# A change to a kernel

A Trainium2 kernel in raw Bass. Each change is traced through the code before it is run; then its result is given, and at the end why.

## The inputs

From the reference program:

~~~python
kernel_name = 'mk_prb_d2_jaxref_r8_78e25d'
~~~

The reference program's inputs, by name, type and shape:

~~~text
L0_attn_x: float32 [8, 256, 256]
L0_attn_Wq: float32 [256, 256]
L0_attn_Wk: float32 [256, 256]
L0_attn_Wv: float32 [256, 256]
L0_attn_Wo: float32 [256, 256]
L0_ffn_gate_w: float32 [8, 256]
L0_ffn_shared_wg: float32 [352, 256]
L0_ffn_shared_wu: float32 [352, 256]
L0_ffn_shared_wd: float32 [256, 352]
L0_ffn_exp_wg: float32 [8, 176, 256]
L0_ffn_exp_wu: float32 [8, 176, 256]
L0_ffn_exp_wd: float32 [8, 256, 176]
L1_attn_W_d_q: float32 [85, 256]
L1_attn_b_d_q: float32 [85]
L1_attn_q_norm_g: float32 [85]
L1_attn_q_norm_b: float32 [85]
L1_attn_W_u_q: float32 [256, 85]
L1_attn_b_u_q: float32 [256]
L1_attn_W_d_kv: float32 [136, 256]
L1_attn_b_d_kv: float32 [136]
L1_attn_kv_norm_g: float32 [128]
L1_attn_kv_norm_b: float32 [128]
L1_attn_W_u_kv: float32 [384, 128]
L1_attn_b_u_kv: float32 [384]
L1_attn_W_o: float32 [256, 256]
L1_attn_b_o: float32 [256]
L1_ffn_gate_W_packed: int32 [2048, 128]
L1_ffn_gate_scales: float32 [2048, 8]
L1_ffn_up_W_packed: int32 [2048, 128]
L1_ffn_up_scales: float32 [2048, 8]
L1_ffn_down_W_packed: int32 [256, 1024]
L1_ffn_down_scales: float32 [256, 64]
~~~

## The kernel

This version passes the check below. Parts that the changes do not touch are left out, as marked.

~~~python
from contextlib import ExitStack
import concourse.bass as bass
from concourse import mybir
F32 = mybir.dt.float32
F32R = mybir.dt.float32r
BF16 = mybir.dt.bfloat16
F16 = mybir.dt.float16
I32 = mybir.dt.int32
U16 = mybir.dt.uint16
U32 = mybir.dt.uint32
ALU = mybir.AluOpType
ACT = mybir.ActivationFunctionType
AX = mybir.AxisListType
P = 128
D = 256
# ... lines 16 to 18 left out
NT = 512
G = TOKENS // NT
EPS = 1e-5
E_FF, N_EXP, SH_FF = 176, 8, 352
T0 = 3
ST_M = [128, 128, SH_FF - 256]
SU_W = SH_FF + N_EXP
HALVES, HG = 2, 2
TT = HG * NT // P
TILES = 23
PAIRS = (TILES + 1) // 2
# ... lines 30 to 49 left out
O_QKV = 3 * KD * D
# ... lines 51 to 60 left out
R_COLS = R_START + 24
ROUTE_STEPS = 31
ROUND = float(2 ** 23 + P - 1)
# ... lines 64 to 68 left out
A_O = A_UKV + 2 * D
WA_COLS = A_O + KD * D
# ... lines 71 to 76 stand in the diff
W4_AT = dict(zip((8, 10, 12, 14, 16, 18, 20, 22, 24, 26, 30, 32, 34, 36, 38, 40, 42, 44), range(6, 2 * NQ)))
W4_ORDER = (6, 7, 8, 0, 1, 9, 10, 11, 4, 5, 2, 3)
# ... lines 79 to 81 left out
def transformer_blocks(nc, xT, xtok, w0, wa, turn_w, biasc, biasv, cols, spread_c, bo, ones_c, ident_c, identb_c,
                       mask_c, ones_rows, route_c, qs4, x1s, w4s, xs0, xs1, ys0, ys1, out):
    ctx = ExitStack()
    with ctx:
        def sb(name, shape, dt, where=ctx):
            return where.enter_context(nc.sbuf_tensor(name, shape, dt))
        def sem(name):
            return ctx.enter_context(nc.semaphore(name))
        wh = sb("wh", [P, W0_COLS], F32R)
# ... lines 91 to 98 left out
        ones = sb("ones", [P, P], F32)
        epsb = sb("epsb", [P, 1], F32)
        identf = sb("identf", [P, P], F32)
        slot = sb("slot", [P, HALVES, 2, TT], I32)
        share = sb("share", [P, HALVES, 2, TT], F32)
        w_at = sb("w_at", [1, HALVES, 24], I32)
# ... lines 105 to 110 left out
        cy = ExitStack()
        yl = sb("yl", [P, KD, SEQ], F32R, cy)
# ... lines 113 to 119 stand in the diff
        xl = sb("xl", [P, KD, NT], F32R)
        act = sb("act", [P, 2, NT], F32)
# ... lines 122 to 129 left out
        c0 = ExitStack()
        cl = ExitStack()
        late = sb("late", [P, 2 * O_QKV], F32, cl)
        cl.close()
        wqh = sb("wqh", [P, O_QKV], F32R, c0)
        wql = sb("wql", [P, O_QKV], F32R, c0)
        unit = sb("unit", [P, 1], F32, c0)
        rc = sb("rc", [P, R_COLS], F32, c0)
        bx = sb("bx", [P, 4, 6], F32, c0)
        mvx = sb("mvx", [P, G, 4, 2], F32, c0)
        sdx = sb("sdx", [P, G + 1, 4], F32, c0)
        rsx = sb("rsx", [P, G, 4], F32, c0)
# ... lines 142 to 148 stand in the diff
        cv = ExitStack()
        hth = sb("hth", [P, 2, D], F32R, cv)
        htl = sb("htl", [P, 2, D], F32R, cv)
        cv.close()
        vs = sb("vs", [P, 2, NT], F32, c0)
# ... lines 154 to 156 left out
        ws = sb("ws", [P, 2, 2, QW], I32, c0)
# ... lines 158 to 208 left out
        pv = ctx.enter_context(nc.psum_tensor("pv", [P, NT], F32))
# ... lines 210 to 216 left out
        s_whi = sem("weights_hi")
# ... lines 218 to 226 left out
            sem, ("v_scaled", "kv", "kv_summed", "vhat", "vhat_hi", "vhat_split"))
        s_oproj = sem("vhat_used")
# ... lines 229 to 235 stand in the diff
                  "expert_down", "expert_rows"))
        s_yd = [sem(f"expert_rows_out{i}") for i in range(2)]
# ... lines 238 to 240 left out
        s_gu, s_act, s_h, s_hh, s_hl, s_dn = map(
# ... lines 242 to 252 left out
        s_qkv, s_vb, s_turnw, s_spread = map(sem, ("qkv", "v_biased", "rotary_in_weights", "spread_ready"))
# ... lines 254 to 281 left out
            return token_rows(g)[:, i, :]
        def logit_part(u):
# ... lines 284 to 294 stand in the diff
            return 2 * ((t + 1) % 2)
        def back_rows(c):
# ... lines 297 to 303 left out
        def turned_in(q):
# ... lines 305 to 307 left out
            if q == TILES - 2:
                return PAIRS
# ... lines 310 to 312 left out
        def pair_of(q):
            return PAIRS * (q // TILES) + q % TILES // 2
        def pair_tiles(pp):
# ... lines 316 to 322 stand in the diff
            if pp == HALVES * PAIRS - 1:
                return xn[:, 2:2 + pair_tiles(pp), :]
            b = 2 * (pp % 2)
            return rows_out[:, b:b + pair_tiles(pp), :]
        def pair_rows(dram, pp):
            a = 2 * (pp % PAIRS)
            return dram[a * P:(a + pair_tiles(pp)) * P, :].rearrange("(t p) d -> p t d", p=P)
# ... lines 330 to 374 left out
        def _(sp):
# ... lines 376 to 409 left out
            def rows_load(pp):
                h = pp // PAIRS
# ... lines 412 to 422 stand in the diff
            def clear(h):
                rows = xs_d[h].rearrange("(t p) d -> p t d", p=P)
                sp.dma_start(rows, yg[:, 0, :].unsqueeze(1).to_broadcast([P, TILES, D])).then_inc(s_fill[h], 16)
# ... lines 426 to 433 left out
            sp.dma_start(identf[:, :], ident_c).then_inc(s_ident, 16)
# ... lines 435 to 470 left out
            rows_load(0)
            rows_load(1)
# ... lines 473 to 481 stand in the diff
                    w4_out(4 + q // 7)
# ... lines 483 to 498 left out
            sp.wait_ge(s_ey, HALVES * TILES)
            for done in s_yd:
                sp.wait_ge(done, 16 * PAIRS)
# ... lines 502 to 538 left out
        def _(pe):
# ... lines 540 to 560 left out
            def back(c):
                pe.wait_ge(s_cw, c + 1)
                if c == 0:
                    pe.wait_ge(s_rt, ROUTE_STEPS * HALVES)
# ... lines 565 to 577 left out
            def turn_tokens(g):
# ... lines 579 to 583 left out
                for k in range(KD):
                    for i in range(4):
                        mm = pe.transpose(acc[:, k, i * P:(i + 1) * P], tokens(g, i)[:, k * P:(k + 1) * P], identf[:, :])
                    mm.then_inc(s_xt, 1)
# ... lines 588 to 594 stand in the diff
                                      identf[ST_M[2]:ST_M[2] + N_EXP, ST_M[2]:ST_M[2] + N_EXP])
                mm.then_inc(s_lg, 1)
            def counts(h):
                pe.wait_ge(s_rt, ROUTE_STEPS * h + 12)
# ... lines 599 to 606 stand in the diff
                if g and m == 0 and j != 1:
                    pe.wait_ge(s_h, T0 * g - (j == 0))
                if m == 1 and j == 1:
                    pe.wait_ge(s_vs, 2 * g + 1)
                if m == 1 and j == 2:
                    pe.wait_ge(s_kv, 2 * g + 1)
                xi, xo = x_parts(g)
                for k in range(KD):
                    if m == 0 and j == 0:
                        pe.wait_ge(s_xl0, KD * g + k + 1)
                    s = w0k(which * KD * D, D, k, m * P, (m + 1) * P)
                    mm = prod(ring[bank[m]][:, :], (wqh[:, s], wql[:, s]), xi[:, k, :], xo[:, k, :], k == 0, k == KD - 1)
                mm.then_inc(done, 1)
            def shared(g, t):
# ... lines 621 to 638 left out
                mm.then_inc(s_gu, 1)
# ... lines 640 to 651 left out
            def attn_out(g):
                pe.wait_ge(s_vhl, 2 * g + 2)
                pe.wait_ge(s_xl0, KD * min(g + 2, G))
                for m in range(KD):
                    for k in range(KD):
                        s = w0k(O_O, D, k, m * P, (m + 1) * P)
# ... lines 658 to 664 stand in the diff
                    pe.wait_ge(s_h, T0 * G)
# ... lines 666 to 672 stand in the diff
                                     max_val=(N_EXP - 1) * E_COLS)
            def expert_in(q, at):
# ... lines 675 to 687 left out
            def turn_gated(q):
# ... lines 689 to 693 left out
                for c in range(2):
                    mm = pe.transpose(turned_bank(q)[:, c * P:(c + 1) * P],
                                      gates[:, 2 + q % 2, c * E_CH:(c + 1) * E_CH], identf[:, :])
                mm.then_inc(s_eth, 1)
            def expert_out(q, at):
# ... lines 699 to 705 stand in the diff
                for c in range(2):
                    tok = slice(c * P, (c + 1) * P)
                    gi, go = hth[0:E_CH, q % 2, tok], htl[0:E_CH, q % 2, tok]
                    cols = bass.ds(at + (O_E + 4 * E_FF + c * D), D)
                    pe.matmul(o, gi, wh[0:E_CH, cols], start=c == 0, stop=False, skip_group_check=True)
                    pe.matmul(o, gi, wl[0:E_CH, cols], start=False, stop=False, skip_group_check=True)
                    mm = pe.matmul(o, go, wh[0:E_CH, cols], start=False, stop=c == 1, skip_group_check=True)
# ... lines 713 to 732 left out
            for g in range(G):
# ... lines 734 to 748 left out
                shared(g, 2)
                attn_out(g)
# ... lines 751 to 762 stand in the diff
                shared_down(g, 2)
            at = [None] * HALVES * TILES
            pe.wait_ge(s_rt, ROUTE_STEPS)
            at[0] = expert_at(0)
            for q in range(HALVES * TILES):
                expert_in(q, at[q])
                if q == HALVES * TILES - 1:
# ... lines 770 to 773 left out
                if q + 1 < HALVES * TILES:
                    if q + 1 == TILES:
                        pe.wait_ge(s_rt, ROUTE_STEPS * HALVES)
# ... lines 777 to 809 left out
            def up_k(nb):
# ... lines 811 to 813 left out
                for m in range(KD):
                    s = slice(A_UKV + m * P, A_UKV + (m + 1) * P)
                    o = ring[2][:, m * SEQ:(m + 1) * SEQ]
                    for part in (cth, ctl):
                        pe.matmul(o, spread[0:D_QR, :], part[0:D_QR, 0, :], start=part is cth, stop=False,
                                  skip_group_check=True)
# ... lines 820 to 831 left out
            def scores(nb, *fills):
                for j in fills:
# ... lines 834 to 847 left out
                    for n, h in enumerate(heads):
                        o = ring[j % 2][:, n * width:(n + 1) * width]
                        pe.matmul(o, qT[0:SLOT, h, i * P:(i + 1) * P], kT[0:SLOT, h, 0:width], start=True, stop=False,
                                  skip_group_check=True)
                        mm = pe.matmul(o[:, i * P:(i + 1) * P], ident[:, :], maskq[:, :], start=False, stop=True,
                                       skip_group_check=True)
# ... lines 854 to 861 left out
            def probs(nb, *fills):
                for f in fills:
                    if f == 0:
                        pe.wait_ge(s_ones, 16)
                        pe.wait_ge(s_md, 32 * (nb + 1))
                        pe.wait_ge(s_mx, 12 * nb + 12)
                    if f >= 2:
                        pe.wait_ge(s_e, 12 * nb + f - 1)
                    hg, part = f // 3, f % 3
                    kt = 0 if part < 2 else 1
                    heads = range(4 * hg + 2 * part, 4 * hg + 2 * part + 2) if kt == 0 else \
                        range(4 * hg, 4 * hg + 4)
                    width = SEQ - kt * P
                    for n, h in enumerate(heads):
                        o = ring[f % 2][:, n * width:(n + 1) * width]
                        pe.matmul(o, kT[0:SLOT + 2, h, kt * P:(kt + 1) * P], qT[0:SLOT + 2, h, kt * P:SEQ], start=True,
                                  stop=False, skip_group_check=True)
                        mm = pe.matmul(o[:, 0:P], ident[:, :], maskk[:, :], start=False, stop=True,
                                       skip_group_check=True)
                    mm.then_inc(s_sT, 1)
            def values(nb, hg):
# ... lines 883 to 893 left out
                for i in range(2):
                    for hn in range(4):
                        o = bank[:, (4 * i + hn) * 51:(4 * i + hn + 1) * 51]
                        for kt in range(i + 1):
# ... lines 898 to 902 left out
                            pe.matmul(o, ph[:, slot, col:col + P], vv, start=kt == 0, stop=False,
                                      skip_group_check=True)
                            mm = pe.matmul(o, pl[:, slot, col:col + P], vv, start=False, stop=kt == i,
                                           skip_group_check=True)
# ... lines 907 to 930 left out
            for g in range(G):
                b0, b1 = 2 * g, 2 * g + 1
                def gate1(t):
                    n = T0 * G + g * T1 + t
                    if g == 0 and t == 0:
                        pe.wait_ge(s_w4, 2 * (step_of(5) + 1))
                    elif g == 0 and t % 4 == 0:
                        pe.wait_ge(s_w4in[t // 4 - 1], 32)
                    if g == 0 and t == 4:
                        pe.wait_ge(s_w4, 4 * NQ)
                    if g == 0 and t == 0:
                        pe.wait_ge(s_yo, HALVES * PAIRS - 1)
                    if t == 9:
                        pe.wait_ge(s_vb, b1 + 1)
                    elif t == 15 and g < G - 1:
                        pe.wait_ge(s_std, g + 2)
                    elif not second_gate(t):
                        pe.wait_ge(s_act, n - second_gate(t - 1))
                    half1(g, t, 0).then_inc(s_gate, 1)
                def up1(t):
                    n = T0 * G + g * T1 + t
                    pe.wait_ge(s_h, n)
                    if g == 0 and t == 0:
                        pe.wait_ge(s_yo, HALVES * PAIRS)
                    half1(g, t, 1).then_inc(s_gu, 1)
                def down1(t):
                    if t == 0:
                        pe.wait_ge(s_res, G + g)
                    down(T0 * G + g * T1 + t, down_at(t), P, t == T1 - 1, t == 0)
                gate1(0)
                up1(0)
                turn_latents(b0)
                gate1(1)
# ... lines 964 to 973 stand in the diff
                latents(b1)
                down1(2)
# ... lines 976 to 979 left out
                gate1(4)
                scores(b0, 2, 3)
                up1(4)
# ... lines 983 to 989 left out
                gate1(5)
                scores(b0, 8, 9)
                up1(5)
                scores(b0, 10, 11)
# ... lines 994 to 1005 stand in the diff
                up1(7)
                probs(b0, 2, 3)
                down1(6)
                probs(b0, 4, 5)
                gate1(8)
                probs(b0, 6, 7)
                values(b0, 0)
# ... lines 1013 to 1020 stand in the diff
                up1(9)
                scores(b1, 0, 1)
                down1(8)
                scores(b1, 2, 3)
                turn_y(b0)
                gate1(10)
                scores(b1, 4, 5)
                up1(10)
# ... lines 1029 to 1045 left out
                probs(b1, 0, 1)
                up1(13)
                probs(b1, 2, 3)
                down1(12)
                probs(b1, 4, 5)
                gate1(14)
                probs(b1, 6, 7)
                values(b1, 0)
# ... lines 1054 to 1061 stand in the diff
                up1(15)
                down1(14)
# ... lines 1064 to 1068 left out
                down1(15)
                project(b1)
        @block.scalar
        def _(a):
# ... lines 1073 to 1075 left out
            def ln_std(n):
                a.wait_ge(s_var, n - G + 1)
# ... lines 1078 to 1083 stand in the diff
                for n in which:
                    a.wait_ge(s_stage[n % NS], 16 * (n // NS + 1))
                    if n == TURNED:
                        a.wait_ge(s_turnw, 3)
                    a.activation(pieces[n][1], staged(n), ACT.Copy).then_inc(s_whi, 1)
# ... lines 1089 to 1093 left out
            def activate(n, bank, rows, func):
                a.wait_ge(s_gu, n + 1)
# ... lines 1096 to 1108 left out
            def tokens_hi(g):
                for k in range(KD):
                    a.wait_ge(s_xt, KD * g + k + 1)
                    if g >= 2 and k == 0:
                        a.wait_ge(s_gu, T0 * (g - 1))
                    a.activation(x_parts(g)[0][:, k, :], acc[:, k, :], ACT.Copy).then_inc(s_xh0, 1)
            def logit_rows(g):
# ... lines 1116 to 1118 left out
                else:
                    a.wait_ge(s_gu, T0 * (g + 1))
# ... lines 1121 to 1123 left out
            def scores_of(h):
                a.wait_ge(s_lg, h + 1)
                if h:
                    a.wait_ge(s_rt, ROUTE_STEPS * h)
                a.activation(rt[:, 0, :], logit_bank(h)[:, 0:N_EXP * TT], ACT.Sigmoid).then_inc(s_sig, 1)
# ... lines 1129 to 1136 left out
            def rows_hi(pp):
                a.wait_ge(s_tx, pp + 1)
# ... lines 1139 to 1153 left out
            def weigh_first(c):
# ... lines 1155 to 1157 left out
                if c == 0:
                    a.wait_ge(s_rt, ROUTE_STEPS * HALVES)
                a.activation(first, first, ACT.Copy, scale=share[:, h, 0, i:i + 1]).then_inc(s_cw0, 1)
            def expert_rows(pp):
                n = pair_tiles(pp)
                a.wait_ge(s_ey, TILES * (pp // PAIRS) + 2 * (pp % PAIRS) + n)
# ... lines 1164 to 1173 left out
            weights(2)
            for g in range(G):
# ... lines 1176 to 1179 left out
                if g == 0:
                    weights(3, 4)
# ... lines 1182 to 1187 stand in the diff
                if g >= 2:
                    scales_hi((g - 2) * 2)
                for t in range(T0):
# ... lines 1191 to 1194 left out
                        logit_rows(g)
                    activate(n, ring[gate_bank(t)], ST_M[t], ACT.Silu)
# ... lines 1197 to 1210 stand in the diff
                if turned_in(q) is not None:
                    rows_hi(turned_in(q))
# ... lines 1213 to 1216 left out
                if q == 16:
                    a.wait_ge(s_disp[1], 16 * 2 * TT)
# ... lines 1219 to 1299 left out
            for g in range(G):
                b0, b1 = 2 * g, 2 * g + 1
                tile = lambda t: T0 * G + g * T1 + t
                gelu = lambda t: activate1(tile(t))
# ... lines 1304 to 1312 left out
                gelu(0)
                hi(0)
                affine_latents(b0)
                gelu(1)
# ... lines 1317 to 1325 stand in the diff
                gelu(3)
# ... lines 1327 to 1330 left out
                gelu(4)
# ... lines 1332 to 1385 left out
        def _(pool):
# ... lines 1387 to 1392 left out
            def weights(*which):
                for n in which:
                    pool.wait_ge(s_whi, n + 1)
                    low(pieces[n][2], staged(n), pieces[n][1]).then_inc(s_wlo[1], 1)
            def w4_parts(k):
# ... lines 1398 to 1401 left out
                if in_place(k):
                    pool.wait_ge(s_dn, T0 * G)
                    if at + QW > O_E + E_COLS:
                        pool.wait_ge(s_ey, TILES + 2 * N_EXP)
                    elif at + QW > O_E:
                        pool.wait_ge(s_ey, TILES + N_EXP)
# ... lines 1408 to 1413 left out
                pool.tensor_tensor(hi, w, scl_h[:, n % 2, :], ALU.mult).then_inc(s_w4, 1)
                pool.tensor_tensor(lo, w, scl(n), ALU.mult).then_inc(s_w4, 1)
            def rows_out_to(h, *tiles):
                pool.wait_ge(s_rt, ROUTE_STEPS * h + 28)
# ... lines 1418 to 1422 left out
            def rows_back(c):
                h, i = c // TT, c % TT
                if c in (0, 7):
                    for done in s_yd:
                        pool.wait_ge(done, 16 * PAIRS // 2 * (1 if c == 0 else HALVES))
# ... lines 1428 to 1432 left out
                elif c == 3:
                    pool.wait_ge(s_disp[1], 16 * 2 * TT)
# ... lines 1435 to 1491 left out
            def split_values(nb):
# ... lines 1493 to 1503 left out
                pool.tensor_tensor(part(2), vf, part(1), ALU.subtract).then_inc(s_vsp, 1)
            for g in range(G):
                n0 = T0 * G + g * T1
                b0, b1 = 2 * g, 2 * g + 1
                def probs_lo(nb, *fills):
                    for f in fills:
# ... lines 1510 to 1514 left out
                        pool.tensor_tensor(pl[:, n % NP, :], exps(n), ph[:, n % NP, :],
                                           ALU.subtract).then_inc(s_plp, 1)
# ... lines 1517 to 1544 left out
        def _(v):
            def sub(dst, src, hi):
                return v.tensor_tensor(dst, src, hi.bitcast(F32), ALU.subtract)
            def ln_centre(n):
                v.wait_ge(s_cadd, 4 * (n - G + 1))
                v.wait_ge(s_mean, n - G + 1)
                if n == G:
                    v.wait_ge(s_gu, T0 * G)
                mean = ln_bank(n).unsqueeze(1).to_broadcast([P, KD, NT])
                v.tensor_tensor(xc[:, :, :], xg(n), mean, ALU.subtract).then_inc(s_xc, 1)
# ... lines 1555 to 1559 left out
            def ln_scale(n):
                v.wait_ge(s_rstd, 4 * (n - G + 1))
                v.tensor_tensor(xc[:, :, :], xc[:, :, :], std_of(n)[:, :].unsqueeze(1).to_broadcast([P, KD, NT]),
                                ALU.mult).then_inc(s_xn, 1)
            def ln_lo(n):
                v.wait_ge(s_xh, n - G + 1)
                sub(xl[:, :, :], xc[:, :, :], xh[:, :, :]).then_inc(s_xl, 1)
            def weights(*which):
                for n in which:
                    v.wait_ge(s_whi, n + 1)
                    sub(pieces[n][2], staged(n), pieces[n][1]).then_inc(s_wlo[0], 1)
# ... lines 1571 to 1579 left out
            def token_norm(g):
# ... lines 1581 to 1583 left out
                for i in range(4):
                    v.tensor_scalar(tokens(g, i), tokens(g, i), mvx[:, g, i, 0:1], rsx[:, g, i:i + 1],
                                    ALU.subtract, ALU.mult).then_inc(s_xnn, 1)
# ... lines 1587 to 1592 left out
            ei = lambda ap: ap.rearrange("p (e i) -> p e i", i=TT)
            over_e = lambda ap: ap.unsqueeze(2).to_broadcast([P, TT, N_EXP])
            over_i = lambda ap: ap.unsqueeze(2).to_broadcast([P, N_EXP, TT])
            def choose(h, a):
# ... lines 1597 to 1603 left out
                else:
                    v.wait_ge(s_rt, n - 1)
                    v.scalar_tensor_tensor(out=ie(score), in0=first, scalar=-2.0, in1=ie(rt[:, 0, :]), op0=ALU.mult,
                                           op1=ALU.add).then_inc(s_rt, 1)
# ... lines 1608 to 1610 left out
                v.tensor_tensor(ie(rt[:, 1, :]), ie(score), over_e(best[:, a, :]), ALU.is_ge).then_inc(s_rt, 1)
                v.wait_ge(s_rt, n + 2)
                v.tensor_tensor(ie(rt[:, 2, :]), ie(rt[:, 1, :]), desc, ALU.mult).then_inc(s_rt, 1)
                v.wait_ge(s_rt, n + 3)
                v.tensor_reduce(total[:, a, :], ie(rt[:, 2, :]), AX.X, ALU.max).then_inc(s_rt, 1)
                v.wait_ge(s_rt, n + 4)
                v.tensor_tensor(ei(pick[:, a, :]).rearrange("p e i -> p i e"), ie(rt[:, 2, :]), over_e(total[:, a, :]),
                                ALU.is_equal).then_inc(s_rt, 1)
# ... lines 1619 to 1625 stand in the diff
                v.reciprocal(total[:, 1, :], total[:, 0, :]).then_inc(s_rt, 1)
                v.wait_ge(s_rt, r + 14)
                v.scalar_tensor_tensor(out=share[:, h, :, :], in0=best[:, :, :], scalar=ROUTE_SCALE,
                                       in1=total[:, 1:2, :].to_broadcast([P, 2, TT]), op0=ALU.mult,
# ... lines 1630 to 1636 stand in the diff
                v.wait_ge(s_rt, r + 16)
                v.tensor_tensor_scan(incl, rc[:, R_MASK:R_MASK + n], tot, 0.0, ALU.mult, ALU.add).then_inc(s_rt, 1)
                v.wait_ge(s_rt, r + 17)
                v.tensor_scalar(size, ei(incl)[:, :, TT - 1], ROUND, None, ALU.add).then_inc(s_rt, 1)
                v.wait_ge(s_rt, r + 18)
# ... lines 1642 to 1663 stand in the diff
                                ALU.add).then_inc(s_rt, 1)
                v.wait_ge(s_rt, r + 27)
# ... lines 1666 to 1672 stand in the diff
                v.tensor_reduce(rt[0:1, 3, 0:24], past, AX.X, ALU.add).then_inc(s_rt, 1)
                v.wait_ge(s_rt, r + 30)
                v.tensor_scalar(w_at[0:1, h, :], rt[0:1, 3, 0:24], float(N_EXP - 1), float(E_COLS), ALU.min,
                                ALU.mult).then_inc(s_rt, 1)
            def attention(g, m):
# ... lines 1678 to 1682 left out
                v.tensor_tensor(vfl[:, m, :], ring[(1, 0)[m]][:, :], vs[:, m, :], ALU.mult).then_inc(s_kv, 1)
                v.wait_ge(s_kv, n + 1)
                for b in range(NT // SEQ):
                    cols = slice(b * SEQ, (b + 1) * SEQ)
                    v.tensor_tensor_scan(kvt[:, m, cols], unit[:, :].to_broadcast([P, SEQ]), vfl[:, m, cols], 0.0,
                                         ALU.mult, ALU.add).then_inc(s_scan, 1)
                v.wait_ge(s_scan, 2 * n + 2)
                v.wait_ge(s_q, n + 1)
                v.tensor_tensor(vfl[:, m, :], ring[(2, 1)[m]][:, :], kvt[:, m, :], ALU.mult).then_inc(s_vh, 1)
# ... lines 1692 to 1695 left out
            def residual(g):
                v.wait_ge(s_dn, T0 * (g + 1))
                v.wait_ge(s_x[g % 2], 16 * (g // 2 + 1))
                v.tensor_tensor(xg(g), xg(g), acc[:, :, :], ALU.add).then_inc(s_res, 1)
# ... lines 1700 to 1703 left out
            def expert_gated(q):
# ... lines 1705 to 1707 left out
                v.tensor_tensor(gates[:, 2 + q % 2, 0:E_FF], gates[:, q % 2, 0:E_FF], ring[q % 2][:, E_FF:2 * E_FF],
                                ALU.mult).then_inc(s_eh, 1)
# ... lines 1710 to 1713 left out
            def weigh_rows(c):
# ... lines 1715 to 1717 left out
                v.scalar_tensor_tensor(out=rows[:, 1, :], in0=rows[:, 1, :], scalar=share[:, h, 1, i:i + 1],
                                       in1=rows[:, 0, :], op0=ALU.mult, op1=ALU.add).then_inc(s_cw, 1)
            def add_rows(c):
# ... lines 1721 to 1724 left out
                v.tensor_tensor(to, to, back_bank(c).rearrange("p (k t) -> p k t", k=KD),
                                ALU.add).then_inc(s_cadd, 1)
            def turn_weights():
# ... lines 1728 to 1731 left out
                v.tensor_tensor(own, own, part(1), ALU.mult).then_inc(s_turnw, 1)
                v.tensor_tensor(part(0), part(0), part(2), ALU.mult).then_inc(s_turnw, 1)
                v.wait_ge(s_turnw, 2)
                v.tensor_tensor(own, own, part(0), ALU.add).then_inc(s_turnw, 1)
# ... lines 1736 to 1743 left out
            def code_join(k):
                j, n = k % 2, k // 2
                if j == 0:
                    v.wait_ge(s_sclh, n + 1)
                    v.scalar_tensor_tensor(out=scl(n), in0=scl(n), scalar=F4_UNIT,
                                           in1=scl_h[:, n % 2, :], op0=ALU.mult, op1=ALU.subtract).then_inc(s_scll, 1)
# ... lines 1750 to 1752 left out
            def gated(n, bank, rows):
# ... lines 1754 to 1758 left out
                v.tensor_tensor(hf[0:rows, n % 2, :], act[0:rows, n % 2, :], bank[0:rows, :],
                                ALU.mult).then_inc(s_h, 1)
            v.memset(epsb[:, :], EPS).then_inc(s_prep, 1)
            v.memset(unit[:, :], 1.0).then_inc(s_prep, 1)
# ... lines 1763 to 1773 left out
            for g in range(G):
# ... lines 1775 to 1784 left out
                for t in range(T0):
# ... lines 1786 to 1789 left out
                    if g == 0 and t == 1:
                        weights(6)
                    if g == 0 and t == 2:
                        token_norm(2)
                        token_norm(3)
                    if g == 1 and t == 0:
# ... lines 1796 to 1804 stand in the diff
                    if g == 2 and t == 0:
                        owners(0)
# ... lines 1807 to 1825 left out
            def bias_latents(nb):
# ... lines 1827 to 1830 left out
                v.tensor_tensor(c[:, :, :], ring[2][:, :].rearrange("p (t n) -> p t n", t=2)[:, :, 0:C_W], both(bc[:, :]),
                                ALU.add).then_inc(s_c, 1)
# ... lines 1833 to 1879 left out
            def gated1(n):
                v.wait_ge(s_act, n + 1)
                v.wait_ge(s_gu, n + 1)
                v.tensor_tensor(hf[:, n % 2, :], hf[:, n % 2, :], pv[:, :], ALU.mult).then_inc(s_h, 1)
            def norm_latents(nb):
# ... lines 1885 to 1888 left out
                for t in range(2):
                    for w in range(2):
                        i = 2 * t + w
                        v.tensor_scalar(cn[:, t, seg[w]], c[:, t, seg[w]], mv[:, i, 0:1], crs[:, i:i + 1],
                                        ALU.subtract, ALU.mult).then_inc(s_cn, 1)
# ... lines 1894 to 1899 left out
            def turn_bias():
                v.wait_ge(s_const, 16 * 9)
                v.tensor_tensor(bqc[:, :, :], gb[:, C_BQ:C_BQ + 4].rearrange("p (i m) -> p i m", i=2),
                                gb[:, C_COS:C_COS + 4].rearrange("p (i m) -> p i m", i=2), ALU.mult).then_inc(s_turnw, 1)
                v.wait_ge(s_turnw, 4)
                v.tensor_tensor(bqc[:, 0, :], bqc[:, 0, :], bqc[:, 1, :], ALU.add).then_inc(s_turnw, 1)
            def q_rest(nb):
                v.wait_ge(s_q0, 2 * nb + 2)
                for m in range(KD):
                    v.scalar_tensor_tensor(out=qf[:, m, :], in0=ring[2][:, m * SEQ:(m + 1) * SEQ],
                                           scalar=bqc[:, 0, m:m + 1], in1=qp[:, 0, m, :], op0=ALU.add,
                                           op1=ALU.subtract).then_inc(s_qr, 1)
            def q_third(nb):
                v.wait_ge(s_q1, nb + 1)
                v.tensor_tensor(qp[:, 2, :, :], qf, qp[:, 1, :, :], ALU.subtract).then_inc(s_q2, 1)
            def k_rest(nb):
                v.wait_ge(s_k0, 2 * nb + 2)
                for m in range(KD):
                    v.scalar_tensor_tensor(out=kf[:, m, :], in0=ring[2][:, m * SEQ:(m + 1) * SEQ],
                                           scalar=gb[:, C_BK + m:C_BK + m + 1], in1=kp[:, 0, m, :], op0=ALU.add,
                                           op1=ALU.subtract).then_inc(s_kr, 1)
            def k_third(nb):
                v.wait_ge(s_k1, nb + 1)
                v.tensor_tensor(kp[:, 2, :, :], kf, kp[:, 1, :, :], ALU.subtract).then_inc(s_k2, 1)
            def bias_v(nb):
# ... lines 1925 to 1927 left out
                v.tensor_tensor(vf.rearrange("p t h d -> p t (h d)"), tiles(ring[2]), both(bv[:, :]),
                                ALU.add).then_inc(s_vb, 1)
# ... lines 1930 to 1938 left out
            def split_max(nb):
                v.wait_ge(s_mx, 12 * (nb + 1))
                v.tensor_scalar(nm[:, :, 0, :], mx[:, :, :], -1.0, None, ALU.mult).then_inc(s_nm, 1)
                v.wait_ge(s_nm, 2 * nb + 1)
                v.scalar_tensor_tensor(out=nm[:, :, 1, :], in0=mx[:, :, :], scalar=-1.0, in1=nm[:, :, 0, :],
                                       op0=ALU.mult, op1=ALU.subtract).then_inc(s_nm, 1)
            def normalize(nb, hg):
# ... lines 1946 to 1950 left out
                v.tensor_reduce(ys[:, :, :], bank, AX.X, ALU.add).then_inc(s_yst, 1)
# ... lines 1952 to 1954 left out
                v.tensor_tensor(y[:, :, 4 * hg:4 * hg + 4, :],
                                ys[:, :, 0:DH].rearrange("p (i h) d -> p i h d", i=2),
                                yr[:, :].rearrange("p (i h) -> p i h", i=2).unsqueeze(3).to_broadcast([P, 2, 4, DH]),
                                ALU.mult).then_inc(s_yn, 1)
# ... lines 1959 to 1964 left out
            def probs_lo(nb, hg):
                n = 12 * nb + 3 * hg + 2
                v.wait_ge(s_pha, 2 * (n // 3) + 2)
                v.tensor_tensor(pl[:, n % NP, :], exps(n), ph[:, n % NP, :], ALU.subtract).then_inc(s_pld, 1)
# ... lines 1969 to 1973 left out
            for g in range(G):
                b0, b1 = 2 * g, 2 * g + 1
                tile1 = lambda t: gated1(T0 * G + g * T1 + t)
# ... lines 1977 to 1979 left out
                tile1(0)
# ... lines 1981 to 1983 left out
                tile1(1)
                q_rest(b0)
# ... lines 1986 to 1993 stand in the diff
                tile1(3)
# ... lines 1995 to 2190 left out
~~~

## The check

Each version is built for the chip and then run in the instruction-level simulator with its race detector on. The run must end, and the outputs must be finite and agree with the reference within bounds. A version can fail by a data race, a semaphore race, a deadlock, NaN or inf, wrong values, a read of memory that it has not written, or a refusal by the build. The simulator fills memory that was never written with NaN and refuses most reads of bytes that still belong to an earlier tile.

## Change 1, to the kernel above

~~~diff
--- before.py
+++ after.py
@@ -71,6 +71,7 @@
 NS = 4
 STAGE = E_COLS
 EARLY, TURN_W = 13, 15
+FLIGHT = 4
 QW = 512
 NQ = 3 * MLP // QW
 F4_UNIT = 2.0 ** 14
@@ -113,7 +114,7 @@
         cy.close()
         sq = sb("sq", [P, KD, NT], F32)
         cr = ExitStack()
-        rt = sb("rt", [P, 8, N_EXP * TT], F32, cr)
+        rs = sb("rs", [P, 3, N_EXP * TT], F32, cr)
         cr.close()
         std = sb("std", [P, NT], F32)
         xh = sb("xh", [P, KD, NT], F32R)
@@ -142,7 +143,7 @@
         pick = sb("pick", [P, 2, N_EXP * TT], F32, c0)
         best = sb("best", [P, 2, TT], F32, c0)
         total = sb("total", [P, 2, TT], F32, c0)
-        filled = sb("filled", [P, 3, N_EXP], F32, c0)
+        sizes = sb("sizes", [P, N_EXP], F32, c0)
         place_f = sb("place_f", [P, 2, TT], F32, c0)
         xn = sb("xn", [P, 4, D], F32, c0)
         lgt1 = sb("lgt1", [P, NT], F32, c0)
@@ -229,7 +230,7 @@
         s_up, s_lgt, s_lg, s_sig, s_rt, s_pfx = map(
             sem, ("up_ahead", "logit_rows", "logits", "scores", "route_steps", "counts"))
         s_disp = [sem(f"rows_out{i}") for i in range(2)]
-        s_xs = [sem(f"rows_in{i}") for i in range(2)]
+        s_xs = [sem(f"rows_in{i}") for i in range(FLIGHT)]
         s_tx, s_xth, s_xtl = map(sem, ("rows_turned", "rows_hi", "rows_split"))
         s_egu, s_sil, s_eh, s_eth, s_hth, s_htl, s_ey, s_yo = map(
             sem, ("expert_gate_up", "expert_activated", "expert_gated", "expert_turned", "expert_hi", "expert_split",
@@ -284,11 +285,14 @@
             rows = slice(ST_M[2], ST_M[2] + N_EXP)
             return (lgt0, lgt1)[u][rows, :]
         def logit_bank(h):
-            return pv[:, 0:N_EXP * TT]
+            return rt[:, 0, :]
         def count_bank(h):
-            return pv[:, P:2 * P]
+            return pv[:, 2 * P:3 * P]
         def up_bank(g, t):
             return pm if t == T0 - 1 and g % HG == 1 else ring[gate_bank(t) + 1]
+        tables = pv[:, :].rearrange("p (a n) -> p a n", n=N_EXP * TT)
+        rt = tables[:, 0:4, :]
+        filled = pv[:, 3 * P:3 * P + 3 * N_EXP].rearrange("p (a e) -> p a e", e=N_EXP)
         def x_parts(g):
             return (xh, xl) if g % 2 == 0 else (xh1, xl1)
         def gate_bank(t):
@@ -316,7 +320,10 @@
             first = 2 * (pp % PAIRS)
             return min(2, TILES - first)
         xs_d, ys_d = (xs0, xs1), (ys0, ys1)
-        rows_in = late[:, 4 * D:8 * D].rearrange("p (b d) -> p b d", d=D)
+        rows_late = late[:, 4 * D:8 * D].rearrange("p (b d) -> p b d", d=D)
+        rows_xh = xh[:, :, :].rearrange("p k t -> p (k t)").bitcast(F32).rearrange("p (b d) -> p b d", d=D)
+        def rows_in(pp):
+            return (rows_xh, rows_late)[pp % FLIGHT // 2][:, 2 * (pp % 2):2 * (pp % 2) + pair_tiles(pp), :]
         rows_out = act[:, :, :].rearrange("p a (b d) -> p (a b) d", d=D)
         gates = hf[:, :, :].rearrange("p a (b d) -> p (a b) d", d=D)
         def rows_from(pp):
@@ -412,11 +419,12 @@
                 if pp % PAIRS == 0:
                     sp.wait_ge(s_disp[h], 16 * 2 * TT)
                 if pp == 0:
+                    sp.wait_ge(s_gu, T0 * (G - 1))
+                if pp == 2:
                     sp.wait_ge(s_q, 2 * G)
-                if pp >= 2:
-                    sp.wait_ge(s_tx, pp - 1)
-                b = 2 * (pp % 2)
-                sp.dma_start(rows_in[:, b:b + pair_tiles(pp), :], pair_rows(xs_d[h], pp)).then_inc(s_xs[pp % 2], 16)
+                if pp >= FLIGHT:
+                    sp.wait_ge(s_tx, pp - FLIGHT + 1)
+                sp.dma_start(rows_in(pp), pair_rows(xs_d[h], pp)).then_inc(s_xs[pp % FLIGHT], 16)
             def rows_store(pp):
                 sp.wait_ge(s_yo, pp + 1)
                 sp.dma_start(pair_rows(ys_d[pp // PAIRS], pp), rows_from(pp)).then_inc(s_yd[pp % 2], 16)
@@ -473,9 +481,11 @@
             for q in range(HALVES * TILES):
                 if q == 0:
                     rows_load(2)
+                    rows_load(3)
+                    rows_load(4)
                 turned = turned_in(q)
-                if turned is not None and turned + 2 < HALVES * PAIRS:
-                    rows_load(turned + 2)
+                if turned is not None and turned + FLIGHT < HALVES * PAIRS:
+                    rows_load(turned + FLIGHT)
                 if q >= 3 and pair_done(q - 3) is not None:
                     rows_store(pair_done(q - 3))
                 if q in (0, 7):
@@ -588,7 +598,7 @@
             def turn_logits(h):
                 pe.wait_ge(s_lgt, HG * (h + 1))
                 if h:
-                    pe.wait_ge(s_rt, 25)
+                    pe.wait_ge(s_rt, ROUTE_STEPS)
                 for i in range(TT):
                     mm = pe.transpose(logit_bank(h)[:, i * N_EXP:(i + 1) * N_EXP],
                                       logit_part(i // 4)[:, i % 4 * P:(i % 4 + 1) * P],
@@ -599,8 +609,8 @@
                 if h == 0:
                     pe.wait_ge(s_const, 32)
                 n = N_EXP * TT
-                pe.matmul(count_bank(h)[:, 0:n], rc[:, 0:P], rt[:, 4, :], start=True, stop=True, skip_group_check=True)
-                pe.matmul(count_bank(h)[:, n:2 * n], ones[:, :], rt[:, 4, :], start=True, stop=True,
+                pe.matmul(count_bank(h)[:, 0:n], rc[:, 0:P], rs[:, 0, :], start=True, stop=True, skip_group_check=True)
+                pe.matmul(count_bank(h)[:, n:2 * n], ones[:, :], rs[:, 0, :], start=True, stop=True,
                           skip_group_check=True).then_inc(s_pfx, 1)
             def qkv(g, m, j):
                 which, bank, done = ((2, (0, 3), s_v), (1, (1, 0), s_k), (0, (2, 1), s_q))[j]
@@ -658,7 +668,7 @@
                         mm = prod(acc[:, m, :], (wh[:, s], wl[:, s]), vhh[:, k, :], vhl[:, k, :], k == 0, False)
                 mm.then_inc(s_oproj, 1)
             def turn_rows(pp):
-                pe.wait_ge(s_xs[pp % 2], 16 * (pp // 2 + 1))
+                pe.wait_ge(s_xs[pp % FLIGHT], 16 * (pp // FLIGHT + 1))
                 if pp:
                     pe.wait_ge(s_xtl, pp)
                 else:
@@ -666,7 +676,7 @@
                 for t in range(pair_tiles(pp)):
                     for k in range(KD):
                         mm = pe.transpose(ring[2][:, t * D + k * P:t * D + (k + 1) * P],
-                                          rows_in[:, 2 * (pp % 2) + t, k * P:(k + 1) * P], identf[:, :])
+                                          rows_in(pp)[:, t, k * P:(k + 1) * P], identf[:, :])
                 mm.then_inc(s_tx, 1)
             def expert_at(q):
                 return pe.value_load(w_at[0:1, q // TILES, q % TILES:q % TILES + 1], min_val=LOWEST[q % TILES] * E_COLS,
@@ -699,7 +709,7 @@
                 pp, t = pair_of(q), q % TILES % 2
                 pe.wait_ge(s_htl, q + 1)
                 if pp == 1 and t == 0:
-                    pe.wait_ge(s_rt, ROUTE_STEPS + 25)
+                    pe.wait_ge(s_rt, ROUTE_STEPS * HALVES)
                 if pp >= 2 and t == 0:
                     pe.wait_ge(s_yo, pp - 1)
                 o = (pm, pv)[pp % 2][:, t * D:(t + 1) * D]
@@ -751,12 +761,12 @@
                 if g == 0:
                     pe.wait_ge(s_wlo[0], 3)
                 shared_down(g, 0)
+                if g < G - 1:
+                    qkv(g + 1, 0, 0)
                 if g % HG == 1:
                     counts(g // HG)
                 shared_down(g, 1)
-                if g < G - 1:
-                    qkv(g + 1, 0, 0)
-                else:
+                if g == G - 1:
                     for i in range(2):
                         pe.wait_ge(s_wlo[i], len([n for n in lo_of[i] if n < EARLY]))
                     turn_rows(0)
@@ -964,10 +974,10 @@
                 up1(1)
                 up_q(b0)
                 down1(0)
+                gate1(2)
                 up_k(b0)
-                gate1(2)
+                up1(2)
                 up_v(b0)
-                up1(2)
                 down1(1)
                 gate1(3)
                 up1(3)
@@ -994,12 +1004,12 @@
                 down1(4)
                 if g < G - 1:
                     pe.wait_ge(s_cadd, 4 * g + 8)
+                gate1(6)
                 turn_max(b0)
-                gate1(6)
                 up_q(b1)
                 up1(6)
+                down1(5)
                 up_k(b1)
-                down1(5)
                 gate1(7)
                 probs(b0, 0, 1)
                 up_v(b1)
@@ -1013,8 +1023,8 @@
                 up1(8)
                 probs(b0, 8, 9)
                 values(b0, 1)
+                probs(b0, 10, 11)
                 down1(7)
-                probs(b0, 10, 11)
                 values(b0, 2)
                 gate1(9)
                 values(b0, 3)
@@ -1054,8 +1064,8 @@
                 up1(14)
                 probs(b1, 8, 9)
                 values(b1, 1)
+                probs(b1, 10, 11)
                 down1(13)
-                probs(b1, 10, 11)
                 values(b1, 2)
                 gate1(15)
                 values(b1, 3)
@@ -1078,6 +1088,8 @@
                 a.activation(std_of(n)[:, :], ln_bank(n), ACT.Sqrt, bias=epsb[:, :]).then_inc(s_std, 1)
             def ln_hi(n):
                 a.wait_ge(s_xn, n - G + 1)
+                if n == G:
+                    a.wait_ge(s_tx, HALVES * PAIRS - 2)
                 a.wait_ge(s_gu, T0 * G + T1 * (n - G))
                 a.activation(xh[:, :, :], xc[:, :, :], ACT.Copy).then_inc(s_xh, 1)
             def weights(*which):
@@ -1182,6 +1194,8 @@
                 if g % HG:
                     logit_rows(g)
                 vhat_hi(g, 0)
+                if g == 1:
+                    weights(8, 9)
                 if g % HG:
                     scores_of(g // HG)
                 vhat_hi(g, 1)
@@ -1197,14 +1211,14 @@
                     if t:
                         split_h(n - 1, ST_M[t - 1])
                     if g < 2:
-                        weights(*(((5,), (6,), (7,)), ((8,), (9,), (10,)))[g][t])
+                        weights(*(((5,), (6,), (7,)), ((10,), (11,), ()))[g][t])
                     if t == T0 - 1:
                         split_h(n, ST_M[t])
                 if g == 0:
                     token_std(2)
                     token_std(3)
                 if g == 1:
-                    weights(11, 12)
+                    weights(12)
             rows_hi(0)
             for q in range(HALVES * TILES):
                 expert_act(q)
@@ -1317,9 +1331,9 @@
                 hi(1)
                 q_first(b0)
                 q_second(b0)
+                gelu(2)
                 k_first(b0)
                 k_second(b0)
-                gelu(2)
                 hi(2)
                 if g < G - 1:
                     weigh_first(4 * g + 4)
@@ -1619,7 +1633,7 @@
             def shares(h):
                 r = ROUTE_STEPS * h
                 v.wait_ge(s_rt, r + 11)
-                v.tensor_tensor(rt[:, 4, :], pick[:, 0, :], pick[:, 1, :], ALU.add).then_inc(s_rt, 1)
+                v.tensor_tensor(rs[:, 0, :], pick[:, 0, :], pick[:, 1, :], ALU.add).then_inc(s_rt, 1)
                 v.scalar_tensor_tensor(out=total[:, 0, :], in0=best[:, 1, :], scalar=1e-20, in1=best[:, 0, :],
                                        op0=ALU.add, op1=ALU.add).then_inc(s_rt, 1)
                 v.wait_ge(s_rt, r + 13)
@@ -1630,7 +1644,7 @@
                                        op1=ALU.mult).then_inc(s_rt, 1)
             def offsets(h):
                 r, n = ROUTE_STEPS * h, N_EXP * TT
-                tot, incl = rt[:, 5, :], rt[:, 6, :]
+                tot, incl = rs[:, 1, :], rt[:, 0, :]
                 size, base, end = filled[:, 0, :], filled[:, 1, :], filled[:, 2, :]
                 v.wait_ge(s_pfx, h + 1)
                 v.tensor_scalar(tot, count_bank(h)[:, n:2 * n], float(D), None, ALU.mult).then_inc(s_rt, 1)
@@ -1642,22 +1656,22 @@
                 v.tensor_scalar(size.bitcast(U32), size.bitcast(U32), 0xFFFFFFFF - (P - 1), None,
                                 ALU.bitwise_and).then_inc(s_rt, 1)
                 v.wait_ge(s_rt, r + 19)
-                v.tensor_scalar(base, size, float(2 ** 23), None, ALU.subtract).then_inc(s_rt, 1)
+                v.tensor_scalar(sizes[:, :], size, float(2 ** 23), None, ALU.subtract).then_inc(s_rt, 1)
                 v.wait_ge(s_rt, r + 20)
-                v.tensor_tensor_scan(end, unit[:, :].to_broadcast([P, N_EXP]), base, 0.0, ALU.mult,
+                v.tensor_tensor_scan(end, unit[:, :].to_broadcast([P, N_EXP]), sizes[:, :], 0.0, ALU.mult,
                                      ALU.add).then_inc(s_rt, 1)
                 v.wait_ge(s_rt, r + 21)
-                v.tensor_tensor(base, end, base, ALU.subtract).then_inc(s_rt, 1)
+                v.tensor_tensor(base, end, sizes[:, :], ALU.subtract).then_inc(s_rt, 1)
             def positions(h):
                 r, n = ROUTE_STEPS * h, N_EXP * TT
-                tot, incl, dest, base = rt[:, 5, :], rt[:, 6, :], rt[:, 7, :], filled[:, 1, :]
+                tot, incl, dest, base = rs[:, 1, :], rt[:, 0, :], rs[:, 2, :], filled[:, 1, :]
                 v.tensor_tensor(dest, incl, tot, ALU.subtract).then_inc(s_rt, 1)
                 v.wait_ge(s_rt, r + 23)
                 v.tensor_tensor(dest, dest, count_bank(h)[:, 0:n], ALU.add).then_inc(s_rt, 1)
                 v.wait_ge(s_rt, r + 24)
-                v.tensor_tensor(ei(dest), ei(dest), over_i(base), ALU.add).then_inc(s_rt, 1)
+                v.tensor_tensor(ei(rt[:, 3, :]), ei(dest), over_i(base), ALU.add).then_inc(s_rt, 1)
                 v.wait_ge(s_rt, r + 25)
-                v.tensor_tensor(rt[:, 1:3, :], pick[:, :, :], rt[:, 7:8, :].to_broadcast([P, 2, n]),
+                v.tensor_tensor(rt[:, 1:3, :], pick[:, :, :], rt[:, 3:4, :].to_broadcast([P, 2, n]),
                                 ALU.mult).then_inc(s_rt, 1)
                 v.wait_ge(s_rt, r + 26)
                 v.tensor_reduce(place_f[:, :, :], rt[:, 1:3, :].rearrange("p a (e i) -> p a i e", i=TT), AX.X,
@@ -1666,7 +1680,7 @@
                 v.tensor_copy(slot[:, h, :, :], place_f[:, :, :]).then_inc(s_rt, 1)
             def owners(h):
                 r = ROUTE_STEPS * h
-                past = rt[0:1, 4:7, :].rearrange("p a b -> p (a b)").rearrange("p (j e) -> p j e", e=N_EXP)
+                past = rs[0:1, 0:3, :].rearrange("p a b -> p (a b)").rearrange("p (j e) -> p j e", e=N_EXP)
                 v.tensor_tensor(past, rc[0:1, R_START:R_START + 24].unsqueeze(2).to_broadcast([1, 24, N_EXP]),
                                 filled[0:1, 2:3, :].to_broadcast([1, 24, N_EXP]), ALU.is_ge).then_inc(s_rt, 1)
                 v.wait_ge(s_rt, r + 29)
@@ -1796,9 +1810,9 @@
                         weights(8)
                     if g == 1 and t == 1:
                         choose(0, 1)
+                    if g == 1 and t == 2:
                         shares(0)
                         weights(10)
-                    if g == 1 and t == 2:
                         offsets(0)
                         positions(0)
                         residual(1)
@@ -1986,8 +2000,8 @@
                 q_third(b0)
                 k_rest(b0)
                 k_third(b0)
+                tile1(2)
                 bias_v(b0)
-                tile1(2)
                 back0 = 4 * g + 4
                 if g < G - 1:
                     weigh_rows(back0)
~~~

### Trace

1. Hunks, in order.
   - FLIGHT = 4 is new.
   - SBUF `rt` (8x64 fp32) becomes `rs` (3x64). `filled` in SBUF becomes `sizes` (8 wide).
   - `s_xs` grows from 2 to 4 semaphores.
   - `logit_bank`, `count_bank`, `rt` and `filled` are views of PSUM `pv`.
   - `rows_in` becomes a function over `xh` and `late`.
   - `rows_load` gets new waits (s_gu, s_q, s_tx), and loads 3 and 4 are issued early.
   - `turn_logits` waits for 31 steps. `counts` reads `rs`. `turn_rows` and `expert_out` waits change.
   - `qkv(g+1,0,0)` moves before `counts`.
   - PE order moves in the second phase: gate1/up_k/up1/up_v, turn_max, down1(5), down1(7), down1(13).
   - `ln_hi` gains an s_tx wait. ACT pieces 8 to 11 move earlier. gelu(2) moves before k_first.
   - Routing operands are renamed. `shares(0)` and `weights(10)` move to t == 2. tile1(2) moves before bias_v.

2. Layout of `pv`. TT = 2*512/128 = 8, so N_EXP*TT = 64 and pv's 512 columns are 8 tables of 64. `rt` covers columns 0-255, count_bank 256-383, `filled` 384-407. They are disjoint, inside one 2 KiB bank. `logit_bank(h)[:, i*8:(i+1)*8]` for i = 0..7 covers columns 0-63, in bounds.

3. Is any Vector instruction now given two PSUM tensor inputs? The Trainium skill's PSUM page says the second would be read as zeros.
   - is_ge: score and `best` (SBUF). Multiply: rt1 and desc, which is defined in unseen lines, with `rc` a likely home. is_equal: rt2 and `total`.
   - tot: count_bank alone. incl: `rc` and `rs[1]`. Size: incl alone.
   - end: unit and `sizes`. base: end (PSUM) and `sizes` (SBUF), which explains the new buffer.
   - dest: rt0 minus `rs[1]`, then `rs[2]` plus count_bank. rt3: `rs[2]` plus base. rt1:3: `pick` times rt3.
   - owners: `rc` and end. w_at: rt3 alone.
   Each printed one has at most one. All are 4-byte dtypes, including the U32 bitcast. No printed Pool instruction reads these tables; dispatch waits for step 28, the `slot` copy into SBUF.

4. Step numbers of the Vector chain. pick sum is 12, total 13, reciprocal 14, share 15, tot 16, incl 17, round 18, mask 19, sizes 20, end 21, base 22, dest 23 and 24, rt3 25, products 26, place 27, slot 28, owners 29-31. `sizes` is read after the wait on r+20, and end after r+21. rt3 reads base (22) after r+24, and the products read rt3 after r+25. Every moved operand is written before its read and waited for. incl overwrites rt0 at 17, after all printed readers of the scores.

5. Bank collisions in `pv`. PE counts wait for `ROUTE_STEPS * h + 12`. Step 11 (reads rt2 in pv) is complete, because step 12 waited on r+11. Steps 12-15 touch only SBUF, and step 16 waits s_pfx. Closed. turn_logits(1) waits for 31, so owners(0), steps 29-31, which still use `filled` and `rt` in pv, are over; the old 25 would not have covered them. ACT scores_of waits s_lg, and choose presumably waits s_sig (unseen). In-place Sigmoid uses identical bytes. expert_out's first pv write is pp == 1, t == 0, and waits for 62, the last step of h = 1. Two start=True count matmuls do not accumulate onto each other.

6. Can the longer wait for 62 at q = 2 deadlock? It needs owners(1) on the Vector queue before anything that depends on tile 2's output. Its call is in left-out lines, so the printed code does not close this. For h = 0 the printed order is owners(0) at g == 2, t == 0, before turn_logits(1) in g = 3, which closes that wait.

7. `rs` occupies 768 bytes over `std`'s start, where `rt` took 2048, exactly std's size. The footprint shrinks and no new neighbour is hit.

8. rows_in. xh is 2*512 = 1024 floats, 4 rows of 256. pp%4 = 0,1 go to xh halves 0-1 and 2-3; 2,3 go to late. pp = 11 has one tile. Load 0 waits s_gu >= 9: all shared matmuls of g = 0..2 are complete, and matmuls complete in order, so g = 2's readers of xh are done, while g = 3 uses xh1. Load 2 waits s_q >= 8, guarding wqh/wql under `late`. Load 4 waits s_tx >= 1, load 5 s_tx >= 2, load 23 s_tx >= 20: each is the turn of pp-4. The semaphore for pp waits 16*(pp//4+1). Load pp+4 on the same semaphore is issued only after turn pp, so only one is in flight per semaphore.

9. xh is reused by ln_hi(G), which waits s_tx >= 22. Pairs 0..21 are turned; the last xh pairs are 20 and 21, while 22 and 23 live in late. Exact.

10. SP order. Load 12 is now issued at turned = 8 instead of 10 and blocks on s_disp[1] >= 256. Pair 12 is turned at q = 21, two tiles ahead, so pair 8 is near q = 14 or 15. Before that, pairs up to about 4 are stored, so output buffers last until roughly tile 14. ACT itself waits for the same count at q == 16. Pool's dispatch schedule is left out, so a cycle is possible only if dispatch ends very late.

11. qkv(g+1,0,0) writes ring[0] and waits s_h >= 3(g+1)-1, so tile t = 1 (gate ring[0], up ring[1]) is consumed. attn_out already waited for s_xl0 at KD*(g+2). counts(0) then waits for step 12, now at Vector t == 2; shared(1,2) was issued before, so gated(2) can run. No cycle.

12. ACT pieces 8 and 9 come before scores_of. With NS = 4 they need slots of pieces 4 and 5, and piece 10 needs 6, done at g = 0, t = 1. Vector weights(10) at t == 2 follows ACT's piece 10 at t = 0. Piece 12 needs 8, at Vector g = 1, t = 0. TURNED's value is unseen; were it 11, its wait would move up.

13. Second phase. PE gate1(2), up_k, up1(2), up_v matches ACT gelu(2) before k_first, and Vector k_rest, k_third, tile1(2), bias_v. tile1(2) needs up1(2), which follows up_k; nothing in up_k needs tile 2. up_v needs only k_rest's release of ring[2]. down1(5) before up_k(b1) needs ACT hi(5) before k_first(b1); the b0 pattern has hi(1) before q_first, but hi(5)'s line is unseen. gate1(6) against turn_max's bank is likewise unseen. probs(10, 11) before down1(7) follows values(b0, 1).

14. Weighing. No printed line gives a fault. The riskiest new access is the routing table sharing bank `pv` with PE, closed by `pe.wait_ge(s_rt, ROUTE_STEPS)` and `pe.wait_ge(s_rt, ROUTE_STEPS * HALVES)`. xh reuse is closed by the s_gu and s_tx waits. What remains is a deadlock through unseen order on Vector, Pool or ACT. The forecast is that the version passes.

Verdict before the run: it passes the check (chance of passing: 79 in 100).

### Result

The version passed the check. It also gave the right result on a Trainium2 chip.

## Why change 1 passed

A near version failed with a data race:

~~~text
RaceCondition: Single-core race (core 0)
READ(wh) without proper synchronization with prior op WRITE(wh) which is Activation instruction #39, but this READ is only synchronized with Activation instructions through #38.
Prior Instruction I-8248 : ACT Activation wait:S[weights_in0]>=48 out=[dt.float32r@wh_set+6352:[[12432, 128], [1, 1216]]] in=[dt.float32@stage_set:[[4864, 128], [1, 1216]], 0, 1, 0] func=ActivationFunctionType.Copy  update:S[weights_hi]++1
[cut]
~~~

From that version to this one:

~~~diff
--- before.py
+++ after.py
@@ -1196,5 +1196,5 @@
                 vhat_hi(g, 0)
                 if g == 1:
-                    weights(9)
+                    weights(8, 9)
                 if g % HG:
                     scores_of(g // HG)
@@ -1212,5 +1212,5 @@
                         split_h(n - 1, ST_M[t - 1])
                     if g < 2:
-                        weights(*(((5,), (6,), (7,)), ((8,), (10,), (11,)))[g][t])
+                        weights(*(((5,), (6,), (7,)), ((10,), (11,), ()))[g][t])
                     if t == T0 - 1:
                         split_h(n, ST_M[t])
~~~

The easiest place to break was ScalarE's order of weight pieces. Each piece adds one to `s_whi`, and its consumers run `wait_ge(s_whi, n + 1)`. That count means "piece n is written" only if ScalarE issues pieces in number order. This rule comes from the code.

The version keeps it: `weights(2)`, `weights(3, 4)`, then 5, 6, 7 in group 0. Group 1 runs `weights(8, 9)`, then 10, 11, and finally `weights(12)`.

The near version issued `weights(9)` first and piece 8 later, at t == 0. After pieces 0 to 7, piece 9 raised the count to 9, exactly what a reader of piece 8 awaits. The message fits. The unsynchronised write waits for `weights_in0` at 48 = 16*(8//4 + 1) and reads `stage_set` from its start, so it is piece 8. The read is ordered only through Activation #38, the instruction just before the write, which is #39. That is not piece 9: in the near version `scores_of`, `vhat_hi(g, 1)` and the Silu of t == 0 stand between pieces 9 and 8. The message does not name the reader; likely it is a subtraction for piece 8's low part, such as VectorE's `weights(8)`.

The two differing hunks restore the order. Buffer reuse also holds: `xh` is protected by `a.wait_ge(s_tx, HALVES * PAIRS - 2)`, and the `pv` tables by waits for 31 and 62 routing steps.

The trace in hindsight. The forecast was right. Steps 5, 8 and 9 carried it, on `pv` and `xh` reuse. Step 12 examined the moved pieces for slots and timing but did not ask whether `s_whi` identifies a piece, the risk that the near version exposes. 

Step 3 left out the `in0=first` instruction, whose operand is not printed, and guessed the home of `desc`. Steps 6, 10, 12 and 13 left doubts on unseen lines: owners(1), Pool's dispatch, TURNED, hi(5) and turn_max's bank. Step 6 also guessed where turn_logits(1) stands, and step 13 guessed what up_v needs. The simulator pass settles these for the check; the chip run showed a right result.

To carry over. When a change moves numbered work items whose consumers wait for a shared counter at n + 1, write out the producer's full issue order and check that it still ascends without gaps.
